# Two-layer graph network with routed experts and a quantised feed-forward block

A Trainium2 kernel in raw Bass, and a series of changes to it. Each change is traced through the code, then its result is given.

The kernel runs in phases, each with one instruction stream per engine, ordered against one another by semaphores: it builds count matrices, runs layer 0, aggregates, runs the second dense layer in `layer1_gnn`, and ends in `quantised_ffn`. Node features stay in `X` as ten tiles of 125 rows, handled as five pairs. In `quantised_ffn` the tensor engine transposes each pair through two `TQ` banks, the scalar engine copies them into one of two halves of `qT`, and `products` multiplies that half into three `H` banks, which `products_out` copies into `AG`. `tq_ready` and `tq_done` pass the `TQ` banks back and forth, `h_ready` and `h_done` the `H` banks, with initial additions by the tensor engine that stand for free buffers. `layer1_gnn` streams eight weight chunks through the two buffers of `w1raw`, splitting each into a high and a low part.

## The inputs

The reference program's inputs, by name, type and shape:

~~~text
x: float32 [1250, 1024]
src: int32 [21250]
dst: int32 [21250]
edge_weight: float32 [21250]
L0_gnn_bias: float32 [1024]
L0_ffn_enc_W: float32 [1024, 256]
L0_ffn_enc_b: float32 [256]
L0_ffn_s2c_W: float32 [256, 64]
L0_ffn_s2c_b: float32 [64]
L0_ffn_rW1: float32 [64, 64]
L0_ffn_rb1: float32 [64]
L0_ffn_rW2: float32 [64, 8]
L0_ffn_rb2: float32 [8]
L0_ffn_We1: float32 [8, 64, 128]
L0_ffn_be1: float32 [8, 128]
L0_ffn_We2: float32 [8, 128, 64]
L0_ffn_be2: float32 [8, 64]
L0_ffn_c2s_W: float32 [64, 256]
L0_ffn_c2s_b: float32 [256]
L0_ffn_dec_W: float32 [256, 1024]
L0_ffn_dec_b: float32 [1024]
L0_ffn_ln_g: float32 [1024]
L0_ffn_ln_b: float32 [1024]
L1_gnn_W: float32 [1024, 1024]
L1_gnn_b: float32 [1024]
L1_ffn_w_gate: float32 [384, 1024]
L1_ffn_w_up: float32 [384, 1024]
L1_ffn_w_down: float32 [1024, 384]
~~~

## The kernel

This version passes the check below. Parts that the changes do not touch are left out, as marked.

~~~python
from contextlib import ExitStack
import concourse.bass as bass
import numpy as np
from concourse import mybir
F32 = mybir.dt.float32
F32R = mybir.dt.float32r
BF16 = mybir.dt.bfloat16
F16 = mybir.dt.float16
I16 = mybir.dt.int16
U32 = mybir.dt.uint32
I32 = mybir.dt.int32
ALU = mybir.AluOpType
ACT = mybir.ActivationFunctionType
AX = mybir.AxisListType
RMAX = bass.bass_isa.ReduceOp.max
N = 1250
D = 1024
E = 21250
P = 125
TILES = N // P
PAIRS = TILES // 2
ET = E // P
EH = ET // 2
WIN = 32
BLOCKS = 40
CHUNKS = 10
WCH = D // 128
KD = D // 128
ENDS = 4
MIDDLE = 2
H1 = 256
M1 = 64
EX = 8
QI = 384
QC = QI // 128
PAIR = 2 * P
EPS = 1e-5
RAW = 2
# ... lines 39 to 41 left out
STEPS = 15
COUNT_PART = 4096
MAGIC = 12582912.0
class Link:
    def __init__(self, eng, sem, base=0):
        self.eng, self.sem, self.base, self.n = eng, sem, base, 0
    def __call__(self, ins):
        self.step(ins)
        self.wait()
    def step(self, ins):
        ins.then_inc(self.sem, 1)
        self.n += 1
    def wait(self):
        self.eng.wait_ge(self.sem, self.base + self.n)
def sb(nc, ctx, name, shape, dt=F32):
    return ctx.enter_context(nc.sbuf_tensor(name, shape, dt))
def psum(nc, ctx, name, shape, dt=F32):
    return ctx.enter_context(nc.psum_tensor(name, shape, dt))
def sems(nc, ctx, *names):
    return [ctx.enter_context(nc.semaphore(n)) for n in names]
def build_matrices(nc, src, dst, weight, x, X, ident, WT, CT, deg, dinv, deg_dram):
    with ExitStack() as ctx:
# ... lines 64 to 89 left out
        B = [psum(nc, ctx, f"B{i}", [128, 3 * 512]) for i in range(2)]
        TP = [psum(nc, ctx, f"TP{i}", [128, 512]) for i in range(2)]
# ... lines 92 to 144 left out
        def _(pool):
            pool.memset(ident[:, :], 0.0).then_inc(pool_link, 1)
            pool.wait_ge(pool_link, 1)
            pool.affine_select(out=ident[:, :], in_=ident[:, :], compare_op=ALU.not_equal, fill=1.0, base=0,
                               pattern=[[-1, 128]], channel_multiplier=1).then_inc(ident_ready, 1)
            pool.iota(iota_i[:, :], [[1, BLOCKS * WIN]], base=0, channel_multiplier=0).then_inc(iota_ready, 1)
            pool.iota(first_i[:, 0:BLOCKS], [[WIN, BLOCKS]], base=0, channel_multiplier=0).then_inc(iota_ready, 1)
            pool.iota(first_i[:, BLOCKS:BLOCKS + 2], [[EH, 2]], base=1, channel_multiplier=1).then_inc(iota_ready, 1)
            pool.iota(first_i[:, BLOCKS + 2:], [[-EH, 2]], base=ET, channel_multiplier=-1).then_inc(iota_ready, 1)
            pool.memset(mhalf[:, :], -0.5).then_inc(iota_ready, 1)
            pool.wait_ge(marks_ready, 1)
            pool.partition_all_reduce(most[:, :, :], marks[:, :, :], EH, RMAX).then_inc(most_ready, 1)
            def hold(k):
                pool.tensor_tensor(held[:, k:k + 1], mhalf[0:1, 0:1], mhalf[0:1, 0:1], ALU.add)
            with pool.Fori(0, WCH // 2) as g:
                for par in range(2):
                    for q in range(4):
                        pool.wait_ge(moved[par][q], 64 * g + 64)
                    hold(2 * par)
                    c = 2 * g + par
                    out = WT[:, bass.ds(c, 1), :].rearrange("p a d -> p (a d)")
                    pool.tensor_tensor(out, parts[:, par, 0], parts[:, par, 1], ALU.add).then_inc(loop_link, 1)
                    pool.wait_ge(loop_link, c + 1)
                    hold(2 * par + 1)
                    pool.tensor_tensor(out, out, parts[:, par, 2], ALU.add).then_inc(w_summed, 1)
            pool.wait_ge(deg_in, 16)
            pool.tensor_scalar(deg[:, :], deg[:, :], 1.0, None, ALU.add).then_inc(pool_link, 1)
            pool.wait_ge(pool_link, 2)
            pool.wait_ge(iota_ready, 5)
            pool.tensor_tensor(dinv[:, :], deg[:, :], mhalf[:, :], ALU.pow).then_inc(dinv_ready, 1)
# ... lines 175 to 322 left out
        def _(act):
            for t in range(TILES):
                act.dma_start(X[:, t], x[P * t:P * t + P, :]).then_inc(x_in, 16)
            def copy(g, k, last_pair=False):
                b, q = 8 * g + k, k % 4
                act.wait_ge(block_built, b + 1)
                if k >= 8:
                    act.wait_ge(moved[1][q], 64 * g + 64)
                elif k >= 4:
                    act.wait_ge(moved[0][q], 64 * g + (64 if not last_pair else 16))
                act.activation(block_out[:, q], B[k % 2][:, 0:N], ACT.Copy,
                               accum_out=degrees[:, bass.ds(b, 1)]).then_inc(block_copied, 1)
            def evacuate(g, par):
                for k in range(3):
                    j, m = 4 * k, min(4, TILES - 4 * k)
                    act.wait_ge(turned, 6 * g + 3 * par + k + 7)
                    act.activation(CT[0:P, j:j + m, bass.ds(128 * (2 * g + par), 128)],
                                   TP[(k + par) % 2][0:P, 0:128 * m].rearrange("p (j d) -> p j d", j=m),
                                   ACT.Copy).then_inc(evacuated, 1)
            def body(g, with_w, last):
                for k in (2, 3, 4, 5):
                    copy(g, k, last)
                evacuate(g, 0)
                for k in (6, 7) + (() if last else (8, 9)):
                    copy(g, k, last)
                evacuate(g, 1)
            copy(0, 0)
            copy(0, 1)
            chunk_pairs(act, body)
            act.wait_ge(x_in, 16 * TILES)
def wait_at(eng, sem, value):
    eng.wait_ge(sem, value)
    if not isinstance(value, int):
        eng.nop(nofuse=True)
class Steps:
    def __init__(self, eng, sem, base):
        self.eng, self.sem, self.base, self.n = eng, sem, base, 0
    def __call__(self, ins):
        ins.then_inc(self.sem, 1)
        self.n += 1
        wait_at(self.eng, self.sem, self.base + self.n)
def tile_of(X, i):
    return X[:, bass.ds(i, 1), :].rearrange("p a d -> p (a d)")
def layer0(nc, weights, X, ident, WT, scale4, shift4, deg, dinv, passes):
    (bias0, enc_W, enc_b, s2c_W, s2c_b, rW1, rb1, rW2, rb2, We1, be1, We2, be2, c2s_W, c2s_b,
     dec_W, dec_b, ln_g, ln_b) = weights
    with ExitStack() as ctx:
# ... lines 370 to 419 left out
        TR = [psum(nc, ctx, f"TR{i}", [128, 512]) for i in range(2)]
        Y = [psum(nc, ctx, f"Y{i}", [128, 512]) for i in range(2)]
        DP = [psum(nc, ctx, f"DP{i}", [128, 512]) for i in range(2)]
        F = [psum(nc, ctx, f"F{i}", [128, 512]) for i in range(2)]
# ... lines 424 to 434 left out
        LAST = PAIRS - 1
        LOADS = 17
# ... lines 437 to 441 left out
        def fill(p, k):
            return 8 * p + 4 * (k - 1)
        block = ctx.enter_context(nc.Block())
        @block.sync
        def _(sp):
            loads = []
            def load(tile, ap, slow=False, sem=w_in):
                loads.append(1)
                sp.dma_start(tile, ap, allow_slow_non_contiguous=slow).then_inc(sem, 16)
            def row(v, n):
                return v.rearrange("(a n) -> a n", a=1).broadcast_to([P, n])
            load(bias0r[:, :], row(bias0, D), sem=rows_in)
            load(lnbr[:, :], row(ln_b, D), sem=rows_in)
            load(encW[:, :, :], enc_W.rearrange("(k p) m -> p k m", p=128))
            load(encb[:, :], enc_b.rearrange("(c p) -> p c", p=128), True)
            load(s2cW[:, :, :], s2c_W.rearrange("(k p) m -> p k m", p=128))
            load(s2cb[:, :], s2c_b.rearrange("(p a) -> p a", a=1), True)
            load(rW1s[:, :], rW1)
            load(rb1s[:, :], rb1.rearrange("(p a) -> p a", a=1), True)
            load(rW2s[:, :], rW2)
            load(rb2r[:, :], row(rb2, EX))
            load(We1s[:, :, :], We1.rearrange("e m h -> m e h"))
            load(be1s[:, :], be1.rearrange("e h -> h e"), True)
            load(We2s[:, :, :], We2.rearrange("e h m -> h e m"))
            load(be2r[:, :], row(be2.rearrange("e m -> (e m)"), EX * M1))
            load(c2sW[:, :], c2s_W)
            load(c2sb[:, :], c2s_b.rearrange("(c p) -> p c", p=128), True)
            load(decW[:, :, :], dec_W.rearrange("(k p) d -> p k d", p=128))
            load(decbr[:, :], row(dec_b, D))
            load(lngr[:, :], row(ln_g, D))
            assert len(loads) == LOADS + 2
            sp.wait_ge(rows_in, 32)
            sp.wait_ge(w_in, 16 * LOADS)
# ... lines 475 to 497 left out
            def use(p, u):
                wait_at(pe, f_done[u % 2], 6 * p + u // 2 + 1)
                return F[u % 2]
            def left_bank(p, u):
                wait_at(pe, f_done[u % 2], 6 * p + u // 2 + 2)
# ... lines 503 to 575 left out
        def _(act):
            def evacuate(p, k):
                if k == 2:
                    wait_at(act, f_ready, 12 * p + 1)
                elif not isinstance(p, int):
                    wait_at(act, y_ready, 4 * p)
                for j in range(4):
                    wait_at(act, tr_ready, fill(p, k) + j + 1)
                    act.activation((xT1, xT2)[k - 1][:, 2 * j:2 * j + 2, :].rearrange("p a n -> p (a n)"),
                                   TR[j % 2][:, 0:2 * PAIR], ACT.Copy).then_inc(tr_free, 1)
# ... lines 586 to 588 left out
            def prologue():
                evacuate(0, 1)
# ... lines 591 to 623 left out
        def _(pool):
# ... lines 625 to 628 left out
            def inverse_root(p, k):
                wait_at(pool, var_ready[k - 1], p + 1)
                return pool.tensor_tensor(rstd[:, k - 1], veps[:, k - 1], mhalf[:, :], ALU.pow)
            def first_norms(p):
                for k, vector, added in ((1, bias0r, x_biased), (2, lnbr, x_shifted)):
                    inverse_root(p, k).then_inc(rstd_ready[k - 1], 1)
                    wait_at(pool, xn_ready[k - 1], p + 1)
                    if isinstance(p, int):
# ... lines 637 to 641 left out
            def body(p, n):
                if n is not None:
                    first_norms(n)
                inverse_root(p, 3).then_inc(rstd_ready[2], 1)
                pool.wait_ge(w_in, 16 * LOADS)
                wait_at(pool, normed, p + 1)
# ... lines 648 to 660 left out
        def _(dve):
# ... lines 662 to 664 left out
            def norm(step, p, k, rows):
# ... lines 666 to 672 left out
                step(ins)
                dve.tensor_scalar(veps[:, k], mv[:, k, :, 1], EPS, None, ALU.add).then_inc(var_ready[k], 1)
            def apply(p, k, s, out, rows):
                return dve.tensor_scalar(out, rows, mv[:, k - 1, s, 0:1], rstd[:, k - 1, s:s + 1],
                                         ALU.subtract, ALU.mult)
            def normalise(step, p, k):
                xn = (xn1, xn2)[k - 1]
                norm(step, p, k, lambda s: tile_of(X, 2 * p + s))
                if not isinstance(p, int):
                    wait_at(dve, tr_ready, fill(p, k) - 4)
                wait_at(dve, rstd_ready[k - 1], p + 1)
                for s in range(2):
                    ins = apply(p, k, s, xn[:, s, :], tile_of(X, 2 * p + s))
# ... lines 686 to 693 left out
            def added(p):
                wait_at(dve, y_free, 4 * p + 4 + 2)
# ... lines 696 to 705 left out
            def body(p, n):
# ... lines 707 to 758 left out
                norm(step, p, 3, lambda s: dec[:, s, :])
                wait_at(dve, rstd_ready[2], p + 1)
                for s in range(2):
                    ins = apply(p, 3, s, dec[:, s, :], dec[:, s, :])
# ... lines 763 to 777 left out
            parts(dve.tensor_copy(passes[:, :], most[:, :]))
            dve.wait_ge(scaled, PAIRS)
def quant_view(CT):
    return CT[:, :, :].rearrange("p t d -> p (t d)").bitcast(F32)[:, 0:2 * QC * D].rearrange("p (m d) -> p m d", d=D)
class Dequantise:
# ... lines 783 to 787 left out
    def scales(self, dve, step, w, n):
        if not isinstance(n, int) or n > 0:
            wait_at(dve, self.ready, n)
        step(dve.tensor_reduce(self.buf[:, 0], w, AX.X, ALU.max, apply_absolute_value=True))
# ... lines 792 to 805 left out
def chunk_products(pe, out, high, low, counts, before=None):
    for i in range(TILES):
        if before is not None:
            before(i)
        for part in (high, low):
# ... lines 811 to 815 left out
def aggregate_rest(nc, X, CT, AG, CTf, high, low, A, value, scale4, shift4, passes):
    with ExitStack() as ctx:
        rest_steps, rest_staged, rest_done = sems(nc, ctx, "rest_steps", "rest_staged", "rest_done")
        block = ctx.enter_context(nc.Block())
        def if_needed(eng):
# ... lines 821 to 824 left out
        def _(dve):
            with if_needed(dve):
                step = Steps(dve, rest_steps, 0)
                for i in range(TILES):
                    step(dve.tensor_copy(CTf[:, i, :], CT[0:P, i, 0:N]))
                    step(dve.tensor_tensor(CTf[:, i, :], CT[0:P, i, 0:N], CTf[:, i, :].bitcast(F32), ALU.subtract))
                with dve.Fori(0, KD) as f:
                    step = Steps(dve, rest_steps, 2 * TILES + 4 * f)
                    step(dve.tensor_tensor(value, X[:, :, bass.ds(128 * f, 128)],
                                           scale4[:, :].unsqueeze(2).broadcast_to([P, TILES, 128]), ALU.mult))
                    step(dve.tensor_tensor(value, value, shift4[:, :].unsqueeze(2).broadcast_to([P, TILES, 128]),
                                           ALU.add))
                    step(dve.tensor_copy(high[:, 0], value))
                    step(dve.tensor_tensor(low[:, 0], value, high[:, 0].bitcast(F32), ALU.subtract))
                    dve.sem_inc(rest_staged, 1)
                    wait_at(dve, rest_done, 2 * f + 1)
                    dve.tensor_copy(AG[:, bass.ds(f, 1), :].rearrange("p a n -> p (a n)"), A[0][:, 0:N]
                                    ).then_inc(rest_done, 1)
                    wait_at(dve, rest_done, 2 * f + 2)
        @block.tensor
        def _(pe):
            with if_needed(pe):
                with pe.Fori(0, KD) as f:
                    wait_at(pe, rest_staged, f + 1)
                    chunk_products(pe, A[0], high[:, 0], low[:, 0], CTf).then_inc(rest_done, 1)
def aggregate(nc, X, CT, w1raw, AG, scale4, shift4, passes, w_layer1, w_gate, w_up):
    with ExitStack() as ctx:
# ... lines 852 to 855 left out
        A = [psum(nc, ctx, f"A{i}", [128, 3 * 512]) for i in range(2)]
        aggregate_rest(nc, X, CT, AG, CTf, high, low, A, values[:, 0], scale4, shift4, passes)
        (w1_in, quant_in, counts_even, counts_odd, zeroed, staged_ready, agg_ready, agg_done, valued,
         high_ready, zero_steps) = sems(
            nc, ctx, "w1_in", "quant_in", "counts_even", "counts_odd", "zeroed4", "staged_ready", "agg_ready",
            "agg_done", "valued", "high_ready", "zero_steps")
        GU = quant_view(CT)
        block = ctx.enter_context(nc.Block())
        @block.sync
        def _(sp):
            sp.dma_start(w1raw[:, :, :], w_layer1.rearrange("(k p) d -> p k d", p=128)[:, 0:RAW]).then_inc(w1_in, 16)
            sp.wait_ge(counts_even, TILES // 2)
            sp.wait_ge(counts_odd, TILES // 2)
            sp.dma_start(GU[:, 0:QC], w_gate.rearrange("(m p) d -> p m d", p=128)).then_inc(quant_in, 16)
            sp.dma_start(GU[:, QC:2 * QC], w_up.rearrange("(m p) d -> p m d", p=128)).then_inc(quant_in, 16)
            sp.wait_ge(w1_in, 16)
            sp.wait_ge(quant_in, 32)
        @block.gpsimd
        def _(pool):
            for i in range(1, TILES, 2):
                pool.tensor_copy(CTf[:, i, :], CT[0:P, i, 0:N]).then_inc(counts_odd, 1)
            needed = pool.alloc_register("passes_needed")
            pool.reg_load(needed, passes[0:1, 0:1])
            with pool.If_eq(needed, 1):
                pool.memset(AG[:, :, :].rearrange("p k n -> p (k n)"), 0.0).then_inc(zero_steps, 1)
                pool.wait_ge(zero_steps, 1)
            pool.sem_inc(zeroed, 1)
        @block.scalar
        def _(act):
            def value(f, par):
                wait_at(act, staged_ready, f + 1)
                for i in range(TILES):
                    ins = act.activation(values[:, par, i, :], X[:, i, bass.ds(128 * f, 128)], ACT.Identity,
                                         scale=scale4[:, i:i + 1], bias=shift4[:, i:i + 1])
                ins.then_inc(valued, 1)
                wait_at(act, valued, f + 1)
                wait_at(act, agg_ready, f + 1)
                act.activation(high[:, par], values[:, par], ACT.Copy).then_inc(high_ready, 1)
            with act.Fori(0, KD // 2) as g:
                for par in range(2):
                    value(2 * g + par, par)
        @block.vector
        def _(dve):
            def counts(i):
                dve.tensor_copy(CTf[:, i, :], CT[0:P, i, 0:N]).then_inc(counts_even, 1)
            def remainder(f, par):
                wait_at(dve, agg_ready, f + 1)
                wait_at(dve, high_ready, f + 1)
                dve.tensor_tensor(low[:, par], values[:, par], high[:, par].bitcast(F32), ALU.subtract
                                  ).then_inc(staged_ready, 1)
            def add(f, par):
                wait_at(dve, agg_ready, f + 3)
                at = AG[:, bass.ds(f, 1), :].rearrange("p a n -> p (a n)")
                dve.tensor_tensor(at, A[par][:, 0:N], at, ALU.add).then_inc(agg_done, 1)
            for i in (0, 2, 4):
                counts(i)
            remainder(0, 0)
            for i in (6, 8):
                counts(i)
            remainder(1, 1)
            dve.wait_ge(zeroed, 1)
            with dve.Fori(0, KD // 2 - 1) as g:
                for par in range(2):
                    add(2 * g + par, par)
                    remainder(2 * g + par + 2, par)
            add(KD - 2, 0)
            add(KD - 1, 1)
            dve.wait_ge(agg_done, KD + 2)
        @block.tensor
        def _(pe):
            def products(f, par, before=None):
                wait_at(pe, staged_ready, f + 1 + 2)
                wait_at(pe, agg_done, f + 1)
                chunk_products(pe, A[par], high[:, par], low[:, par], CTf, before).then_inc(agg_ready, 1)
            def tile_ready(i):
                pe.wait_ge((counts_even, counts_odd)[i % 2], i // 2 + 1)
            for free in (agg_ready, agg_done, staged_ready):
                pe.sem_inc(free, 2)
            products(0, 0, tile_ready)
            products(1, 1)
            with pe.Fori(1, KD // 2) as g:
                for par in range(2):
                    products(2 * g + par, par)
def layer1_gnn(nc, X, GU, w1raw, AG, dinv, scale5, shift5, largest, w_layer1, bias1):
    with ExitStack() as ctx:
        W1h = sb(nc, ctx, "W1h", [128, KD, D], F32R)
        W1l = sb(nc, ctx, "W1l", [128, KD, D], F32R)
        agh = sb(nc, ctx, "agh", [128, 2, KD, P], F32R)
        agl = sb(nc, ctx, "agl", [128, 2, KD, P], F32R)
        biasr = sb(nc, ctx, "biasr", [P, D])
        z = sb(nc, ctx, "z", [P, 2, D])
        stats = sb(nc, ctx, "stats5", [P, 2, 2, 6])
        mv = sb(nc, ctx, "mv5", [P, 2, 2])
        veps = sb(nc, ctx, "veps5", [P, 2])
        rstd = sb(nc, ctx, "rstd5", [P, 2])
        nmean = sb(nc, ctx, "nmean5", [P, 2])
        mhalf = sb(nc, ctx, "mhalf5", [P, 2])
        Z = [psum(nc, ctx, f"Z{i}", [128, 512]) for i in range(4)]
        raw_in = sems(nc, ctx, *(f"raw_in{k}" for k in range(RAW)))
        (bias_in, w1_high, w1_split, ag_high, ag_split, z_ready, z_free, zeroed, var_ready, rstd_ready,
         pool_steps, first_steps, loop_steps, last_steps) = sems(
            nc, ctx, "bias_in", "w1_high", "w1_split", "ag_high", "ag_split", "z_ready", "z_free",
            "zeroed", "var_ready5", "rstd_ready5", "pool_steps5", "first_steps5", "loop_steps5", "last_steps5")
        quant = Dequantise(nc, ctx, "gu_quant", D // 32)
        LAST = PAIRS - 1
        X3_STEPS = 8
        block = ctx.enter_context(nc.Block())
        def columns(i):
            return AG[:, :, bass.ds(P * i, P)]
        def weights_of(m):
            return GU[:, bass.ds(m, 1), :].rearrange("p m (b k) -> p (m b) k", k=32)
        @block.sync
        def _(sp):
            sp.dma_start(biasr[:, :], bias1.rearrange("(a n) -> a n", a=1).broadcast_to([P, D])).then_inc(bias_in, 16)
            w1 = w_layer1.rearrange("(k p) d -> p k d", p=128)
            for k in range(RAW, KD):
                sp.wait_ge(w1_split, k - RAW + 1)
                sp.dma_start(w1raw[:, k % RAW], w1[:, k]).then_inc(raw_in[k % RAW], 16)
            for buffer, sem in enumerate(raw_in):
                sp.wait_ge(sem, 16 * len(range(RAW + buffer, KD, RAW)))
            sp.wait_ge(bias_in, 16)
        @block.gpsimd
        def _(pool):
            pool.memset(mhalf[:, :], -0.5).then_inc(zeroed, 1)
            pool.memset(largest[:, :], 0.0).then_inc(zeroed, 1)
            pool.wait_ge(zeroed, 2)
            quant.divide(pool, weights_of(2 * QC - 1), 0)
            quant.multiply(pool, weights_of(2 * QC - 1), 0)
            with pool.Fori(0, PAIRS) as g:
                quant.divide(pool, weights_of(g), g + 1)
                wait_at(pool, var_ready, g + 1)
                pool.tensor_tensor(rstd[:, :], veps[:, :], mhalf[:, :], ALU.pow).then_inc(rstd_ready, 1)
                pool.tensor_scalar(nmean[:, :], mv[:, :, 0], -1.0, None, ALU.mult).then_inc(pool_steps, 1)
                wait_at(pool, rstd_ready, g + 1)
                wait_at(pool, pool_steps, 2 * g + 1)
                pool.tensor_copy(scale5[:, bass.ds(2 * g, 2)], rstd[:, :])
                pool.tensor_tensor(shift5[:, bass.ds(2 * g, 2)], nmean[:, :], rstd[:, :], ALU.mult
                                   ).then_inc(pool_steps, 1)
                quant.multiply(pool, weights_of(g), g + 1)
        @block.tensor
        def _(pe):
            pe.sem_inc(z_free, 4)
            def products(part, k):
                s, half = part // 2, part % 2
                for n, (a, w) in enumerate(((agh, W1h), (agl, W1h), (agh, W1l))):
                    ins = pe.matmul(Z[part][0:P, :], a[:, s, k, :], w[:, k, 512 * half:512 * half + 512],
                                    start=(k == 0 and n == 0), stop=(k == KD - 1 and n == 2))
                return ins
            pe.wait_ge(ag_split, 2)
            for k in range(KD):
                pe.wait_ge(w1_split, k + 1)
                for part in range(4):
                    ins = products(part, k)
                    if k == KD - 1:
                        ins.then_inc(z_ready, 1)
            with pe.Fori(1, PAIRS) as g:
                for part in range(4):
                    wait_at(pe, ag_split, 2 * g + part // 2 + 1)
                    wait_at(pe, z_free, 4 * g + part + 1)
                    for k in range(KD):
                        ins = products(part, k)
                    ins.then_inc(z_ready, 1)
        @block.scalar
        def _(act):
            def high(i, s):
                act.activation(agh[:, s], columns(i), ACT.Copy).then_inc(ag_high, 1)
            high(0, 0)
            high(1, 1)
            for k in range(KD):
                if k >= RAW:
                    act.wait_ge(raw_in[k % RAW], 16 * (k // RAW))
                act.activation(W1h[:, k], w1raw[:, k % RAW], ACT.Copy).then_inc(w1_high, 1)
            with act.Fori(0, LAST) as g:
                for s in range(2):
                    wait_at(act, z_ready, 4 * g + 2 * s + 2)
                    high(2 * g + 2 + s, s)
        @block.vector
        def _(dve):
            def low(i, s):
                wait_at(dve, ag_high, i + 1)
                dve.tensor_tensor(agl[:, s], columns(i), agh[:, s].bitcast(F32), ALU.subtract).then_inc(ag_split, 1)
            def dense(g, s):
                for half in range(2):
                    part = 2 * s + half
                    wait_at(dve, z_ready, 4 * g + part + 1)
                    at = slice(512 * half, 512 * half + 512)
                    dve.scalar_tensor_tensor(z[:, s, at], Z[part][0:P, :], dinv[:, bass.ds(2 * g + s, 1)],
                                             biasr[:, at], ALU.mult, ALU.add).then_inc(z_free, 1)
            def body(step, g, more):
                quant.scales(dve, step, weights_of(g), g + 1)
                for s in range(2):
                    dense(g, s)
                    if more:
                        low(2 * g + 2 + s, s)
                wait_at(dve, z_free, 4 * g + 8)
                for s in range(2):
                    t = tile_of(X, 2 * g + s)
                    ins = dve.scalar_tensor_tensor(t, z[:, s], 0.0, t, ALU.max, ALU.add)
# ... lines 1054 to 1057 left out
                step(ins)
                if more is None or not isinstance(g, int):
                    wait_at(dve, pool_steps, 2 * g)
                for s in range(2):
                    ins = dve.bn_aggr(mv[:, s], stats[:, s].rearrange("p a b -> p (a b)"))
                step(ins)
                dve.tensor_scalar(veps[:, :], mv[:, :, 1], EPS, None, ALU.add).then_inc(var_ready, 1)
                quant.round(dve, step, weights_of(g), g + 1)
                wait_at(dve, rstd_ready, g + 1)
                for s in range(2):
                    ins = dve.tensor_scalar(z[:, s], tile_of(X, 2 * g + s), mv[:, s, 0:1], rstd[:, s:s + 1],
# ... lines 1069 to 1076 left out
            for k in range(KD):
                dve.wait_ge(w1_high, k + 1)
                dve.tensor_tensor(W1l[:, k], w1raw[:, k % RAW], W1h[:, k].bitcast(F32), ALU.subtract
                                  ).then_inc(w1_split, 1)
            step = Steps(dve, first_steps, 0)
            quant.scales(dve, step, weights_of(2 * QC - 1), 0)
            quant.round(dve, step, weights_of(2 * QC - 1), 0)
            dve.wait_ge(bias_in, 16)
            dve.wait_ge(zeroed, 2)
            with dve.Fori(0, LAST) as g:
                body(Steps(dve, loop_steps, X3_STEPS * g), g, True)
            body(Steps(dve, last_steps, 0), LAST, False)
            dve.wait_ge(quant.ready, PAIRS + 1)
def quantised_ffn(nc, X, GU, AG, ident, scale5, shift5, largest, w_down, out):
    with ExitStack() as ctx:
# ... lines 1092 to 1094 left out
        q = sb(nc, ctx, "q", [P, 2, D])
        qT = sb(nc, ctx, "qT", [128, 2, KD, PAIR])
        o_magic = sb(nc, ctx, "o_magic", [128, 2, QC, P])
        oq = sb(nc, ctx, "oq", [128, 2, QC, P])
# ... lines 1099 to 1102 left out
        coef = sb(nc, ctx, "coef5", [P, 2, TILES])
        big2 = sb(nc, ctx, "big2", [128, 2, PAIRS])
        big3 = sb(nc, ctx, "big3", [128, 2, QC])
        TQ = [psum(nc, ctx, f"TQ{i}", [128, 512]) for i in range(2)]
        H = [psum(nc, ctx, f"H{i}", [128, 512]) for i in range(3)]
        O = [psum(nc, ctx, f"O{i}", [128, 512]) for i in range(2)]
        (wd_in, steps, reduced, magic_set, q_ready, tq_ready, tq_done, h_ready, h_done, g_scaled, g_ready, u_scaled,
         sigmoid_done, s_scaled, gated, g2_scaled, o_scaled, oq_ready, o_ready, o_done, stored, q_steps,
         coef_ready, measured, found) = sems(
            nc, ctx, "wd_in", "steps6", "reduced", "magic_set", "q_ready", "tq_ready", "tq_done", "h_ready6",
            "h_done", "g_scaled", "g_ready", "u_scaled", "sigmoid_done", "s_scaled", "gated", "g2_scaled",
            "o_scaled", "oq_ready", "o_ready", "o_done", "stored", "q_steps", "coef_ready", "measured", "found")
        quant = Dequantise(nc, ctx, "wd_quant", KD * QI // 32)
        wd_blocks = wd[:, :, :].rearrange("p c k -> p (c k)").rearrange("p (b k) -> p b k", k=32)
        G, U = AG[:, 0:QC], AG[:, QC:2 * QC]
        S = AG[:, 2 * QC:2 * QC + 2]
        W_FILLS, Q_FILLS = 4 * QC, 4
# ... lines 1120 to 1124 left out
        def _(pool):
            pool.memset(magic[:, :], MAGIC).then_inc(magic_set, 1)
            def reduce(n, a, k):
                pool.wait_ge(found, n + 1)
                pool.partition_all_reduce(red[:, a:a + k], big[:, a:a + k], 128, RMAX).then_inc(reduced, 1)
            reduce(0, 0, 1)
            quant.divide(pool, wd_blocks, 0)
            quant.multiply(pool, wd_blocks, 0)
            reduce(1, 1, 2)
            reduce(2, 3, 1)
            reduce(3, 4, 1)
        @block.vector
        def _(dve):
# ... lines 1138 to 1145 left out
            def integers(g):
                if not isinstance(g, int) or g > 0:
                    wait_at(dve, tq_ready, W_FILLS + Q_FILLS * g)
                lstep = Steps(dve, q_steps, 2 * g)
# ... lines 1150 to 1158 left out
            def measure(g):
                wait_at(dve, h_done, 3 * g + 6)
                dve.tensor_reduce(big2[:, :, bass.ds(g, 1)],
                                  AG[:, 0:2 * QC, bass.ds(PAIR * g, PAIR)].rearrange("p (a m) n -> p a m n", a=2),
# ... lines 1163 to 1166 left out
            quant.scales(dve, step, wd_blocks, 0)
            with dve.Fori(0, PAIRS - 2) as g:
                integers(g + 2)
                measure(g)
            quant.round(dve, step, wd_blocks, 0)
            measure(PAIRS - 2)
            measure(PAIRS - 1)
            dve.wait_ge(measured, PAIRS)
            dve.tensor_reduce(big[:, 1:3], big2[:, :, :], AX.X, ALU.max).then_inc(found, 1)
            dve.wait_ge(reduced, 2)
# ... lines 1177 to 1209 left out
            scales(dve, step, 4, 1)
            dve.tensor_tensor(sc[:, 6:7], sc[:, 5:6], sc[:, 12:13], ALU.mult).then_inc(coef_ready, 1)
            def quantised(i, s):
                wait_at(dve, o_scaled, i + 1)
                wait_at(dve, o_ready, 2 * i + 2)
                dve.tensor_scalar(oq[:, s], o_magic[:, s], -MAGIC, 32767.0, ALU.add, ALU.min).then_inc(oq_ready, 1)
            def add_down(i):
                for half in range(2):
                    wait_at(dve, o_ready, 2 * i + half + 1 + 4)
                    t = tile_of(X, i)[:, 512 * half:512 * half + 512]
                    dve.scalar_tensor_tensor(t, O[half][0:P, :], sc[0:P, 4:5], t, ALU.mult, ALU.add
                                             ).then_inc(o_done, 1)
            quantised(0, 0)
            quantised(1, 1)
            with dve.Fori(0, PAIRS - 1) as g:
                for s in range(2):
                    add_down(2 * g + s)
                    quantised(2 * g + 2 + s, s)
            add_down(TILES - 2)
            add_down(TILES - 1)
        @block.scalar
        def _(act):
            def evacuate_weights(target, fill, chunks):
                act.wait_ge(tq_ready, fill + 1)
                act.activation(target, TQ[fill % 2][:, 0:128 * chunks].rearrange("p (k n) -> p k n", k=chunks),
                               ACT.Copy).then_inc(tq_done, 1)
            def evacuate(g, par):
                if not isinstance(g, int):
                    wait_at(act, h_ready, 3 * g)
                for j in range(Q_FILLS):
                    wait_at(act, tq_ready, W_FILLS + Q_FILLS * g + j + 1)
                    act.activation(qT[:, bass.ds(par, 1), 2 * j:2 * j + 2, :].rearrange("p b a n -> p (b a n)"),
                                   TQ[j % 2][:, 0:2 * PAIR], ACT.Copy).then_inc(tq_done, 1)
            def products_out(g):
                for j in range(QC):
                    wait_at(act, h_ready, 3 * g + j + 1 + 3)
                    act.activation(AG[:, 2 * j:2 * j + 2, bass.ds(PAIR * g, PAIR)],
                                   H[j][:, 0:2 * PAIR].rearrange("p (a n) -> p a n", a=2), ACT.Copy,
                                   scale=sc[:, 0:1]).then_inc(h_done, 1)
            def in_steps(out, value, factor):
                return act.activation(out, value, ACT.Identity, scale=factor, bias=magic[:, :])
            for m in range(2 * QC):
                for j in range(2):
                    evacuate_weights(guT[:, 4 * j:4 * j + 4, 128 * m:128 * m + 128], 2 * m + j, 4)
            act.wait_ge(coef_ready, 1)
            evacuate(0, 0)
            with act.Fori(0, PAIRS - 1) as g:
                evacuate(g + 1, (g + 1) % 2)
                products_out(g)
            products_out(PAIRS - 1)
            for c in range(KD):
                evacuate_weights(wdT[:, :, 128 * c:128 * c + 128], W_FILLS + Q_FILLS * PAIRS + c, QC)
            act.wait_ge(magic_set, 1)
            act.wait_ge(coef_ready, 2)
            def gate_steps(c):
                in_steps(G[:, c], G[:, c], sc[:, 9:10]).then_inc(g_scaled, 1)
            gate_steps(0)
            gate_steps(1)
            for c in range(QC):
                act.wait_ge(g_ready, c + 1)
                if c >= 2:
                    act.wait_ge(gated, c - 1)
                act.activation(S[:, c % 2], G[:, c], ACT.Sigmoid, scale=sc[:, 1:2]).then_inc(sigmoid_done, 1)
                if c + 2 < QC:
                    gate_steps(c + 2)
                act.wait_ge(sigmoid_done, c + 1)
                in_steps(S[:, c % 2], S[:, c % 2], 65536.0).then_inc(s_scaled, 1)
            for c in range(QC):
                in_steps(U[:, c], U[:, c], sc[:, 10:11]).then_inc(u_scaled, 1)
            act.wait_ge(coef_ready, 3)
            for c in range(QC):
                in_steps(G[:, c], G[:, c], sc[:, 7:8]).then_inc(g2_scaled, 1)
            act.wait_ge(coef_ready, 4)
            def down_steps(i, s):
                if not isinstance(i, int):
                    wait_at(act, oq_ready, i - 1)
                in_steps(o_magic[:, s], G[:, :, bass.ds(P * i, P)], sc[:, 6:7]).then_inc(o_scaled, 1)
            down_steps(0, 0)
            down_steps(1, 1)
            with act.Fori(1, PAIRS) as g:
                for s in range(2):
                    down_steps(2 * g + s, s)
        @block.tensor
        def _(pe):
            for free, n in ((tq_done, 2), (h_done, 3), (h_ready, 3), (o_done, 2), (o_ready, 4)):
                pe.sem_inc(free, n)
            def turn_weights(w, at, fill, chunks):
                pe.wait_ge(tq_done, fill + 1)
                for k in range(chunks):
                    ins = pe.transpose(TQ[fill % 2][:, 128 * k:128 * k + 128], w[:, at + 128 * k:at + 128 * k + 128],
                                       ident[:, :])
                ins.then_inc(tq_ready, 1)
            def turn(g):
                wait_at(pe, q_ready, g + 1)
                for j in range(Q_FILLS):
                    wait_at(pe, tq_done, W_FILLS + Q_FILLS * g + j + 1)
                    for c in range(2):
                        for s in range(2):
                            at, f = PAIR * c + P * s, 128 * (2 * j + c)
                            ins = pe.transpose(TQ[j % 2][:, at:at + P], q[:, s, f:f + 128], ident[0:P, 0:P])
                    ins.then_inc(tq_ready, 1)
            def products(g, par):
                wait_at(pe, tq_done, W_FILLS + Q_FILLS * g + Q_FILLS + 2)
                for j in range(QC):
                    wait_at(pe, h_done, 3 * g + j + 1)
                    for m in range(2):
                        for k in range(KD):
                            w = guT[:, k, 128 * (2 * j + m):128 * (2 * j + m) + 128]
                            ins = pe.matmul(H[j][:, PAIR * m:PAIR * m + PAIR], w, qT[:, bass.ds(par, 1), k, :].rearrange("p a n -> p (a n)"),
                                            start=(k == 0), stop=(k == KD - 1))
                    ins.then_inc(h_ready, 1)
            for m in range(2 * QC):
                for j in range(2):
                    turn_weights(GU[:, m], 512 * j, 2 * m + j, 4)
            turn(0)
            with pe.Fori(0, PAIRS - 1) as g:
                turn(g + 1)
                products(g, g % 2)
            products(PAIRS - 1, (PAIRS - 1) % 2)
            pe.wait_ge(quant.ready, 1)
            for c in range(KD):
                turn_weights(wd[:, c], 0, W_FILLS + Q_FILLS * PAIRS + c, QC)
            pe.wait_ge(tq_done, W_FILLS + Q_FILLS * PAIRS + KD + 2)
            with pe.Fori(0, PAIRS) as g:
                for s in range(2):
                    wait_at(pe, oq_ready, 2 * g + s + 1)
                    for half in range(2):
                        wait_at(pe, o_done, 4 * g + 2 * s + half + 1)
                        for k in range(QC):
                            ins = pe.matmul(O[half][0:P, :], oq[:, s, k, :],
                                            wdT[:, k, 512 * half:512 * half + 512], start=(k == 0), stop=(k == QC - 1))
                        ins.then_inc(o_ready, 1)
        @block.sync
        def _(sp):
            sp.dma_start(wd[:, :, :], w_down.rearrange("(c p) k -> p c k", p=128)).then_inc(wd_in, 16)
            with sp.Fori(0, PAIRS) as g:
                for s in range(2):
                    sp.wait_ge(o_done, 4 * g + 2 * s + 2 + 2)
                    sp.nop(nofuse=True)
                    sp.dma_start(out.rearrange("(t p) d -> p t d", p=P)[:, bass.ds(2 * g + s, 1), :],
                                 X[:, bass.ds(2 * g + s, 1), :]).then_inc(stored, 16)
            sp.wait_ge(stored, 16 * TILES)
def program(nc, a, out):
    with ExitStack() as top:
        ident = sb(nc, top, "ident", [128, 128])
        X = sb(nc, top, "X", [P, TILES, D])
        CT = sb(nc, top, "CT", [128, TILES, BLOCKS * WIN], I16)
# ... lines 1357 to 1361 left out
        with ExitStack() as ctx:
            WT = sb(nc, ctx, "WT", [128, WCH, D])
            deg_dram = nc.dram_tensor("deg_dram", (BLOCKS * WIN,), F32).ap()
            build_matrices(nc, a["src"], a["dst"], a["edge_weight"], a["x"], X, ident, WT, CT, deg, dinv, deg_dram)
            layer0(nc, [a["L0_" + n] for n in LAYER0], X, ident, WT, scale4, shift4, deg, dinv, passes)
        AG = sb(nc, top, "AG", [128, KD, N])
        with ExitStack() as ctx:
            w1raw = sb(nc, ctx, "w1raw", [128, RAW, D])
            aggregate(nc, X, CT, w1raw, AG, scale4, shift4, passes, a["L1_gnn_W"], a["L1_ffn_w_gate"],
                      a["L1_ffn_w_up"])
            layer1_gnn(nc, X, quant_view(CT), w1raw, AG, dinv, scale5, shift5, largest, a["L1_gnn_W"], a["L1_gnn_b"])
        quantised_ffn(nc, X, quant_view(CT), AG, ident, scale5, shift5, largest, a["L1_ffn_w_down"], out)
def kernel(**inputs):
# ... lines 1375 to 1378 left out
    args = {k: nc.dram_tensor(f"in_{k}", v.shape, mybir.dt.from_np(v.dtype), kind="ExternalInput").ap()
            for k, v in arrays.items()}
    out = nc.dram_tensor("out", (N, D), F32, kind="ExternalOutput").ap()
# ... lines 1382 to 1385 left out
~~~

## The check

Each version is built for the chip and then run in the instruction-level simulator with its race detector on. The run must end, and the outputs must be finite and agree with the reference within bounds. A version can fail by a data race (a PSUM bank conflict among them), a semaphore race, a deadlock, NaN or inf, wrong values, a read of memory that it has not written, or a refusal by the build. The simulator fills memory that was never written with NaN and refuses most reads of bytes that still belong to an earlier tile.

## Change 1, to the kernel above

~~~diff
--- before.py
+++ after.py
@@ -1253,10 +1253,13 @@
                     evacuate_weights(guT[:, 4 * j:4 * j + 4, 128 * m:128 * m + 128], 2 * m + j, 4)
             act.wait_ge(coef_ready, 1)
             evacuate(0, 0)
-            with act.Fori(0, PAIRS - 1) as g:
-                evacuate(g + 1, (g + 1) % 2)
+            evacuate(1, 1)
+            products_out(0)
+            for g in range(1, PAIRS):
+                if g + 1 < PAIRS:
+                    act.wait_ge(h_ready, 3 * g)
+                    evacuate(g + 1, (g + 1) % 2)
                 products_out(g)
-            products_out(PAIRS - 1)
             for c in range(KD):
                 evacuate_weights(wdT[:, :, 128 * c:128 * c + 128], W_FILLS + Q_FILLS * PAIRS + c, QC)
             act.wait_ge(magic_set, 1)
@@ -1291,7 +1294,7 @@
                     down_steps(2 * g + s, s)
         @block.tensor
         def _(pe):
-            for free, n in ((tq_done, 2), (h_done, 3), (h_ready, 3), (o_done, 2), (o_ready, 4)):
+            for free, n in ((tq_done, 2), (h_done, 3), (o_done, 2), (o_ready, 4)):
                 pe.sem_inc(free, n)
             def turn_weights(w, at, fill, chunks):
                 pe.wait_ge(tq_done, fill + 1)
~~~

The scalar engine's pair loop in `quantised_ffn` is unrolled in Python, with `evacuate`'s `h_ready` wait written out from the third pair on, and the tensor engine no longer adds 3 to `h_ready` at its start. Two things are to be checked: whether every `h_ready` value awaited in `products_out` is reached without that call's own `h_done` increments, and whether each `evacuate` overwrites a `qT` half only after its last reader, `products`, has finished.

With no initial 3, `h_ready` counts only finished groups: `products(g)` adds three per pair. `products_out(0)` still awaits `3 * g + j + 1 + 3`, which is 4 at `j = 0`, so it needs the first group of `products(1)`. The tensor engine comes to that group through `turn(1)`, `products(0)` and `turn(2)`. By then `tq_done` holds 2 from the start, 12 from the weight fills and 8 from `evacuate(0, 0)` and `evacuate(1, 1)`: 22. `turn(2)` awaits 21, 22 and, for its third fill, 23.

Increment 23 belongs to the first copy of `evacuate(2, 0)`, which stands behind `products_out(0)` on the scalar engine. `h_ready` stays at 3 and `tq_done` at 22, each engine waiting for the other. Beyond that, `products(1)` awaits an `h_done` of 4, whose fourth count is the blocked copy itself.

At the second place, `act.wait_ge(h_ready, 3 * g)` covers every group through `products(g - 1)`, the last reader of the half that `evacuate(g + 1, ...)` writes. That place holds; the circle at the first is a deadlock.

Verdict: it deadlocks.

Result: the version deadlocked.

~~~text
DeadlockException: Deadlock detected!
simulate(): machine quiescent with 14 timeline(s) still parked — deadlock:
  Core 0: ACT waits for PE, PE waits for ACT.
  The program has branches, so an instruction said to be still to come may never run.
  Core 0: ACT is stuck at I-7339 (Activation, kernel.py:1246): h_ready6 (Sem217) is 3 and must be >= 4. PE I-7679 (Matmult, kernel.py:1321) adds 1 on each pass of its loop, and PE is stuck in that loop at I-7589; 5 more instructions would add to it.
  Core 0: PE is stuck at I-7589 (EventSemaphore, just before kernel.py:1312): tq_done (Sem216) is 22 and must be >= 23. ACT I-7346 (Activation, kernel.py:1241) would add 1, but com
~~~

## Change 2, to the kernel above

~~~diff
--- before.py
+++ after.py
@@ -1291,7 +1291,7 @@
                     down_steps(2 * g + s, s)
         @block.tensor
         def _(pe):
-            for free, n in ((tq_done, 2), (h_done, 3), (h_ready, 3), (o_done, 2), (o_ready, 4)):
+            for free, n in ((tq_done, 2), (h_done, 3), (o_done, 2), (o_ready, 4)):
                 pe.sem_inc(free, n)
             def turn_weights(w, at, fill, chunks):
                 pe.wait_ge(tq_done, fill + 1)
~~~

The tensor engine in `quantised_ffn` no longer adds 3 to `h_ready` before its work, while every wait on that semaphore keeps its printed value. Two things are to be checked: whether the `h_ready` count awaited by `evacuate` in the loop is reached by `products` calls that do not depend on that `evacuate`, and whether the counts awaited in `products_out` are reached before `products` needs the resulting `h_done` increments.

In the scalar engine's loop `g` is no Python integer, so the first call, `evacuate(g + 1, (g + 1) % 2)` at trip 0, runs `wait_at(act, h_ready, 3 * g)` with the value 3. Nothing adds to `h_ready` any more except `products`, one per `j`, so 3 means that all of `products(0)` has finished. On the tensor engine `turn(g + 1)` precedes `products(g)`, so `turn(1)` must issue first. `tq_done` then stands at 2 from the start, 12 weight fills and 4 from `evacuate(0, 0)`: 18. The fills of `turn(1)` await 17, 18, 19 and 20.

The 19th increment is the first copy of `evacuate(1, 1)`, which stands behind the wait for 3. `products(0)` stands behind the wait for 19. `h_ready` stays at 0, `tq_done` at 18, and the circle is closed.

The second place is faulty too: `products_out(0)` awaits 4, the first group of `products(1)`, while that group awaits an `h_done` of 4, one above the initial 3, which only that copy supplies. The scalar engine stops earlier, so the deadlock arises in `evacuate`.

Verdict: it deadlocks.

Result: the version deadlocked.

~~~text
DeadlockException: Deadlock detected!
simulate(): machine quiescent with 11 timeline(s) still parked — deadlock:
  Core 0: ACT waits for PE, PE waits for ACT.
  The program has branches, so an instruction said to be still to come may never run.
  Core 0: ACT is stuck at I-7340 (EventSemaphore): h_ready6 (Sem217) is 0 and must be >= 3. PE I-7716 (Matmult, kernel.py:1318) would add 1, but comes 38 instructions after I-7626, where PE is stuck; 5 more instructions would add to it.
  Core 0: PE is stuck at I-7626 (EventSemaphore, just before kernel.py:1309): tq_done (Sem216) is 18 and must be >= 19. ACT I-7355 (Activation, kernel.py:1241) would add 1, but comes 4 instructions after I-7340, where ACT is stuck; 11 more instructions would add to it.
[cut]
~~~

## Change 3, to the kernel above

~~~diff
--- before.py
+++ after.py
@@ -1235,10 +1235,10 @@
                                ACT.Copy).then_inc(tq_done, 1)
             def evacuate(g, par):
                 if not isinstance(g, int):
-                    wait_at(act, h_ready, 3 * g)
+                    wait_at(act, h_ready, 3 * g - 3)
                 for j in range(Q_FILLS):
                     wait_at(act, tq_ready, W_FILLS + Q_FILLS * g + j + 1)
-                    act.activation(qT[:, bass.ds(par, 1), 2 * j:2 * j + 2, :].rearrange("p b a n -> p (b a n)"),
+                    act.activation(qT[:, par, 2 * j:2 * j + 2, :].rearrange("p a n -> p (a n)"),
                                    TQ[j % 2][:, 0:2 * PAIR], ACT.Copy).then_inc(tq_done, 1)
             def products_out(g):
                 for j in range(QC):
~~~

In `evacuate` of `quantised_ffn` the `h_ready` wait is lowered by 3, and the `qT` half is selected by indexing with `par` directly instead of through `bass.ds(par, 1)`. Two things are to be checked: whether `products(g - 2)` has finished reading a `qT` half before `evacuate(g, par)` overwrites it, and whether `qT[:, par, ...]` is accepted and addresses the intended half when `par` is a loop expression.

`evacuate(g, par)` overwrites the half last read by `products(g - 2)`. With the initial 3, `h_ready` reaches `3 * g` when that call has finished, so `3 * g - 3` covers only `products(g - 3)`. Each copy also awaits `W_FILLS + Q_FILLS * g + j + 1` on `tq_ready`. At `j = 0` this is 12 + 4g + 1, an increment attached to the last transpose of the first fill of `turn(g)`. The loop issues `turn(g + 1)` before `products(g)`, so `turn(g)` follows every matmul of `products(g - 2)`. The Trainium skill's page "TensorE: Matmul & The Clock Gate" says that matmuls complete in program order and that a transpose is one. The count therefore proves those reads finished.

`qT` is `[128, 2, KD, PAIR]`. The index `par` removes the second dimension, leaving three for `"p a n -> p (a n)"`: 2 × 250 = 500 elements, as many as `TQ[j % 2][:, 0:2 * PAIR]`. The half starts at `par` × 8 × 250 elements, exactly where `bass.ds(par, 1)` starts, with `(g + 1) % 2` as 0 or 1. `products` reads that same half, so both places hold.

Verdict: it passes the check.

Result: the version passed the check.

## Change 4, to the kernel above

~~~diff
--- before.py
+++ after.py
@@ -1242,7 +1242,7 @@
                                    TQ[j % 2][:, 0:2 * PAIR], ACT.Copy).then_inc(tq_done, 1)
             def products_out(g):
                 for j in range(QC):
-                    wait_at(act, h_ready, 3 * g + j + 1 + 3)
+                    wait_at(act, h_ready, 3 * g + j + 1)
                     act.activation(AG[:, 2 * j:2 * j + 2, bass.ds(PAIR * g, PAIR)],
                                    H[j][:, 0:2 * PAIR].rearrange("p (a n) -> p a n", a=2), ACT.Copy,
                                    scale=sc[:, 0:1]).then_inc(h_done, 1)
~~~

The `h_ready` value that `products_out` awaits before copying `H[j]` into `AG` is lowered by 3, while the tensor engine's initial addition of 3 to that semaphore stays. Two things are to be checked: whether the matmuls of pair `g` into `H[j]` have finished when `products_out(g)` reads it, and whether each `h_done` increment still tells `products` that `H[j]` may be overwritten.

The tensor engine's `sem_inc` puts `h_ready` at 3, and `products(0)` raises it to 4, 5 and 6. `products_out(0)` now awaits 1, 2 and 3, all met before any matmul. What remains in front of its first copy is `evacuate(1, 1)`, whose fourth copy awaits the last fill of `turn(1)`. After that fill the tensor engine only starts `products(0)`: eight matmuls of 250 columns for the first half of `H[0]`, then eight for columns 250:500.

That fill awaited the second copy of `evacuate(1, 1)`, so the scalar engine has at most two 500-column copies left, about 603 ns each by the Trainium skill's page "ScalarE: Activation LUTs". The 4,000 matmul columns take at least 1,667 ns at 2.4 GHz. The copy from `H[0][:, 0:2 * PAIR]` thus begins before they have finished, and nothing orders it behind the first write of columns 250:500, which until that write still belong to an earlier PSUM tensor.

The second place fails as well: that early copy brings `h_done` to 4, which admits `products(1)` to `H[0]` although pair 0 was never copied. It would surface at pair 1; the read of unwritten `H[0]` comes first.

Verdict: it reads memory that it has not written, or goes out of bounds.

Result: the version read memory that it had not written, or went out of bounds.

~~~text
RuntimeError: Attempt to read data for psum tensor H0 (id: 21) accessed memory that's potentially conflicting with
  - Z2 (line 59, 
~~~
